# A change to a kernel

A Trainium2 kernel in raw Bass. Each change is traced through the code before it is run; then its result is given, and at the end why.

## The inputs

The reference program's inputs, by name, type and shape:

~~~text
x: float32 [2048, 256]
adj: float32 [2048, 2048]
L0_gnn_W: float32 [256, 256]
L0_gnn_b: float32 [256]
L0_ffn_w_rms1: float32 [256]
L0_ffn_w_rms2: float32 [256]
L0_ffn_W_in: float32 [256, 1024]
L0_ffn_conv_w: float32 [512, 1, 4]
L0_ffn_conv_b: float32 [512]
L0_ffn_W_x: float32 [512, 64]
L0_ffn_W_dt: float32 [32, 512]
L0_ffn_b_dt: float32 [512]
L0_ffn_A_log: float32 [512, 16]
L0_ffn_Dp: float32 [512]
L0_ffn_W_out: float32 [512, 256]
L0_ffn_W_gate: float32 [256, 8]
L0_ffn_W1: float32 [8, 256, 512]
L0_ffn_b1: float32 [8, 512]
L0_ffn_W2: float32 [8, 512, 256]
L0_ffn_b2: float32 [8, 256]
~~~

## The kernel

This version passes the check below. Parts that the changes do not touch are left out, as marked.

~~~python
import math
from contextlib import ExitStack
import concourse.bass as bass
from concourse import mybir
F32 = mybir.dt.float32
ALU = mybir.AluOpType
ACT = mybir.ActivationFunctionType
AX = mybir.AxisListType.X
P = 128
BLK = 512
EPS = 1e-5
SCAN_EPS = 1e-12
def await_ge(eng, sem, value):
    eng.wait_ge(sem, value)
    if not isinstance(value, int):
        eng.nop(nofuse=True)
class Steps:
    def __init__(self, eng, sem, start):
        self.eng, self.sem, self.n, self.start = eng, sem, 0, start
    def did(self, ins):
        ins.then_inc(self.sem, 1)
        self.n += 1
    def wait(self, back=0):
        await_ge(self.eng, self.sem, self.start + (self.n - back))
def build(nc, x, adj, gnn_w, gnn_b, w_rms1, w_rms2, w_in, conv_w, conv_b, w_x, w_dt, b_dt, a_log,
          d_skip, w_out, w_gate, w1, b1, w2, b2, out):
    L, D = x.shape
    DI = w_out.shape[0]
    NS = a_log.shape[1]
    DTR = w_dt.shape[0]
    NE = w_gate.shape[1]
    NT = L // P
    NB = L // BLK
    TB = BLK // P
    CD = D // P
    CI = DI // P
    XD = DTR + 2 * NS
    assert (CD, CI, TB, NB, NS, NE, XD) == (2, 4, 4, 4, 16, 8, 64)
    gnn_rows = nc.dram_tensor("gnn_rows", [L, D], F32, kind="Internal").ap()
    norm_rows = nc.dram_tensor("norm_rows", [L, D], F32, kind="Internal").ap()
    bc_rows = nc.dram_tensor("bc_rows", [2 * NS, L], F32, kind="Internal").ap()
# ... lines 42 to 44 left out
    with ctx:
        def sb(name, shape):
            return ctx.enter_context(nc.sbuf_tensor(name, shape, F32))
        def sem(name):
            return ctx.enter_context(nc.semaphore(name))
        arena = sb("arena", [P, NB, NT, BLK])
        U0, G0, D0, S0 = 0, CI, 2 * CI, 3 * CI
        low = sb("low", [P, 23040])
        def view(at, *dims):
            n = math.prod(dims)
            v = low[:, at:at + n]
            if len(dims) == 2:
                v = v.rearrange("p (a b) -> p a b", a=dims[0])
            elif len(dims) == 3:
                v = v.rearrange("p (a b c) -> p a b c", a=dims[0], b=dims[1])
            return v
# ... lines 61 to 64 left out
        normed = view(8192, TB, D)
        pre = view(9216, TB, D)
        gT = view(10240, CD, BLK)
        preT = view(11264, CD, BLK)
        stage = view(12288, CI, BLK + 4)
# ... lines 70 to 72 left out
        gb_bc = view(18944, D)
# ... lines 74 to 93 left out
        deg = sb("deg", [P, NT])
# ... lines 95 to 99 left out
        stats2 = sb("stats2", [P, TB, 6])
        mv2 = sb("mv2", [P, TB, 2])
        q = sb("q", [P, 2 * TB])
        qr = sb("qr", [P, 2 * TB])
        qt = sb("qt", [P, 2 * TB])
        VECS = 2 * CD + 3 * CI + NE * CI
        vec_rows = sb("vec_rows", [VECS, P])
        vecs = sb("vecs", [P, VECS])
        w1c, w2c = vecs[:, 0:CD], vecs[:, CD:2 * CD]
        cb, bdt, dp = (vecs[:, 2 * CD + i * CI:2 * CD + (i + 1) * CI] for i in range(3))
        B1 = 2 * CD + 3 * CI
        cw = sb("cw", [P, CI, 4])
# ... lines 112 to 126 left out
        ps = ctx.enter_context(nc.psum_tensor("ps", [P, 8, BLK], F32))
# ... lines 128 to 132 left out
        w_kept = sem("w_kept")
# ... lines 134 to 140 left out
        z_made = sem("z_made")
        gcn_done = sem("gcn_done")
        gT_kept = sem("gT_kept")
        wmm_done = sem("wmm_done")
        q_made = sem("q_made")
        q_rooted = sem("q_rooted")
        dve_b = sem("dve_b")
        x1_made = sem("x1_made")
        pre_made = sem("pre_made")
        pre_turned = sem("pre_turned")
        preT_kept = sem("preT_kept")
        inproj_done = sem("inproj_done")
        inproj_used = sem("inproj_used")
        conv_done = sem("conv_done")
# ... lines 155 to 157 left out
        dt_done = sem("dt_done")
        act_soft = sem("act_soft")
        soft_made = sem("soft_made")
        delta_made = sem("delta_made")
        dt_abs = sem("dt_abs")
        dt_relu = sem("dt_relu")
        rows_saved = sem("rows_saved")
# ... lines 165 to 208 left out
        NP_CHUNK = NS * 2
        HEAD = 4
        BODY = 6
        STEPS = (NS - HEAD) // BODY
        SLOTS = 4
        assert (HEAD + STEPS * BODY, STEPS * SLOTS, BODY * 2) == (NS, NE, SLOTS * 3)
        NX = 2 + NE
        CONSTS = 16
        def xrow_block(k):
            return low[:, bass.ds(k * (TB * D), TB * D)].rearrange("p (t d) -> p t d", t=TB)
        @block.sync
        def _(sync):
            def const(to, of):
                sync.dma_start(to, of).then_inc(consts_loaded, 16)
            sync.dma_start(xrow, x.rearrange("(t p) d -> p t d", p=P)).then_inc(x_loaded, 16)
            def load_adj(t, s, first):
                if not first:
                    await_ge(sync, row_summed, t - 3)
                    await_ge(sync, adj_turned, 4 * (t - 3))
                sync.dma_start(ring[:, s, :], adj_t[t, :, :]).then_inc(adj_loaded[s], 16)
            for s in range(4):
                load_adj(s, s, True)
# ... lines 231 to 248 left out
            def save(k):
                await_ge(sync, x1_made, k + 1)
                sync.dma_start(gnn_rows.rearrange("(k t p) d -> k p t d", p=P, t=TB)[k],
                               xrow_block(k)).then_inc(rows_saved, 16)
                await_ge(sync, pre_made, TB * (k + 1))
                sync.dma_start(norm_rows.rearrange("(k t p) d -> k p t d", p=P, t=TB)[k],
                               normed).then_inc(rows_saved, 16)
                await_ge(sync, xdbl_kept, k + 1)
                sync.dma_start(bc_rows.rearrange("n (k l) -> k n l", k=NB)[k],
                               xdbl[DTR:XD, :]).then_inc(bc_saved, 16)
            with sync.Fori(0, NB) as k:
                save(k)
            await_ge(sync, bc_saved, 16 * NB)
            await_ge(sync, rows_saved, 32 * NB)
            sync.wait_ge(phase_a, 4)
            def load_bc(c, n, s, first):
                if not first:
                    await_ge(sync, bu_made, NP_CHUNK * c + 2 * (n - 1))
                    await_ge(sync, weighted, NP_CHUNK * c + 2 * (n - 1))
                sync.dma_start(bc[:, s, :, :],
                               bc_rows.rearrange("(a n) (k l) -> k n a l", a=2, k=NB)[c, n]
                               .partition_broadcast(P)).then_inc(bc_loaded[s], 16)
            def load_rows(c, first):
                if not first:
                    await_ge(sync, out_saved, 16 * c)
                sync.dma_start(acc, norm_rows.rearrange("(k t p) d -> k p t d", p=P, t=TB)[c])\
                    .then_inc(normed_loaded, 16)
            def load_gnn(c):
                await_ge(sync, xm_turned, c + 1)
                sync.dma_start(xm, gnn_rows.rearrange("(k t p) d -> k p t d", p=P, t=TB)[c])\
                    .then_inc(gnn_loaded, 16)
            def store(c):
                await_ge(sync, acc_done, c + 1)
                sync.dma_start(out.rearrange("(k t p) d -> k p t d", p=P, t=TB)[c], acc)\
                    .then_inc(out_saved, 16)
            def head(c, first):
                for n in range(2):
                    load_bc(c, n, n, first)
                if not first:
                    store(c - 2)
                    load_rows(c - 1, False)
                for n in range(2, HEAD):
                    load_bc(c, n, n % 2, False)
            def rest(c):
                with sync.Fori(0, STEPS) as g:
                    for i in range(BODY):
                        load_bc(c, HEAD + BODY * g + i, i % 2, False)
# ... lines 296 to 312 left out
        def _(pool):
# ... lines 314 to 323 left out
            def b_times(c, n, s, hf, first):
                pair = NP_CHUNK * c + 2 * n + hf
                if hf == 0:
                    await_ge(pool, bc_loaded[s], 16 * (c * (NS // 2) + (n - s) // 2 + 1))
                if not first:
                    await_ge(pool, scanned, 2 * (pair - 1))
                pool.tensor_tensor(bu[:, hf, :, :],
                                   arena[:, c, S0 + 2 * hf:S0 + 2 * hf + 2, :],
                                   bc[:, s, 0:1, :].broadcast_to([P, 2, BLK]), ALU.mult)\
                    .then_inc(bu_made, 1)
            def add_up(c, n, hf):
                pair = NP_CHUNK * c + 2 * n + hf
                await_ge(pool, weighted, pair + 1)
                y = arena[:, c, U0 + 2 * hf:U0 + 2 * hf + 2, :]
                pool.tensor_tensor(y, y, yc[:, hf, :, :], ALU.add).then_inc(summed, 1)
# ... lines 339 to 356 left out
            def gate_y(c):
                await_ge(pool, summed, NP_CHUNK * (c + 1))
                pool.tensor_tensor(yg, arena[:, c, U0:U0 + CI, :], arena[:, c, G0:G0 + CI, :],
                                   ALU.mult).then_inc(yg_made, 1)
            chunk(0, True)
            with pool.Fori(1, NB) as c:
# ... lines 363 to 367 left out
        def _(pe):
# ... lines 369 to 375 left out
            ins.then_inc(w_turned, 1)
            pe.wait_ge(w_kept, 2)
            def turn_rows(t, s, first):
                pe.wait_ge(diag_added, t + 1)
                for b in range(4):
                    if not first:
                        pe.wait_ge(adj_kept, 4 * (t - 2) + b + 1)
                    for j in range(4):
                        ins = pe.transpose(ps[:, 4 * (s % 2) + b, j * P:(j + 1) * P],
                                           ring[:, s, (4 * b + j) * P:(4 * b + j + 1) * P], ident[:, :])
                    ins.then_inc(adj_turned, 1)
# ... lines 387 to 389 left out
                for s in range(4):
                    turn_rows(4 * it + s, s, False)
            S_, W_, T_, I_ = 0, 2, 4, 6
            def gcn(k, c):
                for j in range(NT):
                    ins = pe.matmul(ps[:, S_ + c, :], z[:, j, c * P:(c + 1) * P], arena[:, k, j, :],
                                    start=(j == 0), stop=(j == NT - 1))
                ins.then_inc(gcn_done, 1)
            pe.wait_ge(adj_kept, 4 * NT)
            pe.wait_ge(z_made, NT)
            gcn(0, 0)
            gcn(0, 1)
            def block_a(k, first, last):
                pe.wait_ge(gT_kept, 2 * (k + 1))
                for t in range(TB):
                    for c in range(CD):
                        ins = pe.matmul(ps[:, W_ + t // 2, (t % 2) * D:(t % 2 + 1) * D],
                                        gT[:, c, t * P:(t + 1) * P], wT[:, c, :],
                                        start=(c == 0 and t % 2 == 0), stop=(c == CD - 1),
                                        skip_group_check=True)
                    ins.then_inc(wmm_done, 1)
                if not last:
                    gcn(k + 1, 0)
                for t in range(TB):
                    pe.wait_ge(pre_made, TB * k + t + 1)
                    if t == 0 and not first:
                        pe.wait_ge(dt_relu, CI * k)
                    for c in range(CD):
                        ins = pe.transpose(ps[:, T_ + c, t * P:(t + 1) * P],
                                           pre[:, t, c * P:(c + 1) * P], ident[:, :])
                ins.then_inc(pre_turned, 1)
                pe.wait_ge(preT_kept, 2 * (k + 1))
                for m in range(2 * CI):
                    if m >= 2:
                        pe.wait_ge(inproj_used, 2 * CI * k + m - 1)
                    elif not first:
                        pe.wait_ge(dt_relu, CI * k)
                    for c in range(CD):
                        ins = pe.matmul(ps[:, I_ + m % 2, :], win_sb[:, c, m * P:(m + 1) * P],
                                        preT[:, c, :], start=(c == 0), stop=(c == CD - 1))
                    ins.then_inc(inproj_done, 1)
                if not last:
                    gcn(k + 1, 1)
                for c in range(CI):
                    pe.wait_ge(u_made, CI * k + c + 1)
                    ins = pe.matmul(ps[0:XD, W_, :], wx_sb[:, c, :], arena[:, k, U0 + c, :],
                                    start=(c == 0), stop=(c == CI - 1))
                ins.then_inc(xdbl_done, 1)
                pe.wait_ge(xdbl_kept, k + 1)
                for m in range(CI):
                    pe.matmul(ps[:, T_ + m, :], wdt_sb[0:DTR, m * P:(m + 1) * P], xdbl[0:DTR, :],
                              start=True, stop=True).then_inc(dt_done, 1)
            block_a(0, True, False)
            with pe.Fori(1, NB - 1) as k:
                block_a(k, False, False)
            block_a(NB - 1, False, True)
            pe.wait_ge(dt_done, CI * NB)
            pe.nop().then_inc(phase_a, 1)
            pe.wait_ge(phase_a, 4)
            O_, M_ = 4, 6
# ... lines 450 to 501 left out
            def second_layer(c, e, s, half):
                if half == 0:
                    pe.wait_ge(silu_made, 3 * (NE * c + e + 1))
                    pe.wait_ge(w2_loaded[s], 16 * (c * (NE // 2) + (e - s) // 2 + 1))
                pe.wait_ge(acc_made, TB * (NX * c + 1 + e) + 2 * half + 2)
                for t in range(2 * half, 2 * half + 2):
                    for m in range(CI):
                        ins = pe.matmul(ps[:, O_ + half, (t % 2) * D:(t % 2 + 1) * D],
                                        hT[:, s, m, t * P:(t + 1) * P], w2_sb[:, s, m * D:(m + 1) * D],
                                        start=(m == 0 and t % 2 == 0), stop=(m == CI - 1),
                                        skip_group_check=True)
                    ins.then_inc(exp_done, 1)
            def layers(c, e, s):
                first_layer(c, e, s, 0)
                second_layer(c, e - 1, 1 - s, 0)
                first_layer(c, e, s, 1)
                second_layer(c, e - 1, 1 - s, 1)
            def experts(c):
                for half in range(2):
                    first_layer(c, 0, 0, half)
                layers(c, 1, 1)
                with pe.Fori(1, NE // 2) as g:
                    for s in range(2):
                        layers(c, 2 * g + s, s)
                for half in range(2):
                    second_layer(c, NE - 1, 1, half)
# ... lines 528 to 533 left out
        def _(act):
            act.wait_ge(w_turned, 1)
            act.activation(wT, ps[:, 0, :].rearrange("p (a n) -> p a n", a=CD), ACT.Copy)\
                .then_inc(w_kept, 1)
            act.activation(vecs[:, :], ps[:, 1, 0:VECS], ACT.Copy).then_inc(w_kept, 1)
            def keep_rows(t, s):
                blk = (t - s) // 4 if isinstance(t, int) else t_block
                for b in range(4):
                    await_ge(act, adj_turned, 4 * t + b + 1)
                    act.activation(arena[:, blk, 4 * b:4 * b + 4, s * P:(s + 1) * P],
                                   ps[:, 4 * (s % 2) + b, :].rearrange("p (j i) -> p j i", j=4),
                                   ACT.Copy).then_inc(adj_kept, 1)
            t_block = 0
            for s in range(4):
                keep_rows(s, s)
            with act.Fori(1, NT // 4) as it:
                t_block = it
                for s in range(4):
                    keep_rows(4 * it + s, s)
            await_ge(act, row_summed, NT)
            act.wait_ge(pool_made, 6)
            act.activation(sa[:, :], rowsum[:, :], ACT.Sqrt).then_inc(roots_a, 1)
            act.wait_ge(dve_a, 1)
            act.activation(sb_[:, :], mv[:, :, 1], ACT.Sqrt, bias=eps_c[:, :]).then_inc(roots_a, 1)
            await_ge(act, consts_loaded, 16 * CONSTS)
            act.activation(amat[:, :, :], amat[:, :, :], ACT.Exp).then_inc(act_a, 1)
            act.wait_ge(act_a, 1)
            act.activation(ahalf[:, :, :], amat[:, :, :], ACT.Copy, scale=-0.5).then_inc(act_a, 1)
            act.wait_ge(act_a, 2)
            act.activation(amat[:, :, :], amat[:, :, :], ACT.Copy, scale=-1.0).then_inc(act_a, 1)
            S_, W_, T_, I_ = 0, 2, 4, 6
            def block_a(k, first):
                await_ge(act, gcn_done, 2 * k + 1)
                if not first:
                    await_ge(act, wmm_done, TB * k)
                act.activation(gT[:, 0, :], ps[:, S_, :], ACT.Copy).then_inc(gT_kept, 1)
                await_ge(act, q_made, k + 1)
                act.activation(qr[:, :], q[:, :], ACT.Sqrt).then_inc(q_rooted, 1)
                await_ge(act, pre_turned, k + 1)
                act.activation(preT[:, 0, :], ps[:, T_, :], ACT.Copy, scale=w1c[:, 0:1])\
                    .then_inc(preT_kept, 1)
                for m in range(CI):
                    await_ge(act, inproj_done, 2 * CI * k + m + 1)
                    if m == 0 and not first:
                        await_ge(act, conv_done, (CI + 1) * k + 1)
                    act.activation(stage[:, m, 3:3 + BLK], ps[:, I_ + m % 2, :], ACT.Copy)\
                        .then_inc(inproj_used, 1)
                for m in range(CI):
                    await_ge(act, inproj_done, 2 * CI * k + CI + m + 1)
                    act.activation(arena[:, k, G0 + m, :], ps[:, I_ + m % 2, :], ACT.Silu)\
                        .then_inc(inproj_used, 1)
                for m in range(CI):
                    await_ge(act, conv_done, (CI + 1) * k + m + 2)
                    act.activation(arena[:, k, U0 + m, :], arena[:, k, U0 + m, :], ACT.Silu,
                                   bias=cb[:, m:m + 1]).then_inc(u_made, 1)
                await_ge(act, xdbl_done, k + 1)
                if not first:
                    await_ge(act, bc_saved, 16 * k)
                act.activation(xdbl[0:XD, :], ps[0:XD, W_, :], ACT.Copy).then_inc(xdbl_kept, 1)
                for m in range(CI):
                    await_ge(act, dt_done, CI * k + m + 1)
                    act.activation(arena[:, k, D0 + m, :], ps[:, T_ + m, :], ACT.Abs,
                                   bias=bdt[:, m:m + 1]).then_inc(dt_abs, 1)
                dl = arena[:, k, D0:D0 + CI, :]
                await_ge(act, dt_abs, CI * (k + 1))
                act.activation(dl, dl, ACT.Exp, scale=-1.0).then_inc(act_soft, 1)
                await_ge(act, act_soft, k + 1)
                act.activation(dl, dl, ACT.Ln, bias=1.0).then_inc(soft_made, 1)
            block_a(0, True)
            with act.Fori(1, NB) as k:
                block_a(k, False)
            await_ge(act, soft_made, NB)
            act.activation(gmax[:, 0:1], eps_c[:, :], ACT.Exp).then_inc(phase_a, 1)
            act.wait_ge(phase_a, 4)
            act.wait_ge(act_a, 3)
            def load_w1(e, s):
                act.dma_start(w1_sb[:, s, :].rearrange("p (a n) -> p a n", a=CD),
                              w1.rearrange("e (a p) n -> e p a n", p=P)[e]).then_inc(w1_loaded[s], 16)
            def load_w2(e, s):
                act.dma_start(w2_sb[:, s, :].rearrange("p (a n) -> p a n", a=CI),
                              w2.rearrange("e (a p) n -> e p a n", p=P)[e]).then_inc(w2_loaded[s], 16)
            def decay(c, n, hf, first):
                pair = NP_CHUNK * c + 2 * n + hf
                if not first:
                    await_ge(act, weighted, pair - 1)
                for m in range(2 * hf, 2 * hf + 2):
                    act.activation(ps[:, m, :], arena[:, c, D0 + m, :], ACT.Exp,
                                   scale=amat[:, m, bass.ds(n, 1)]).then_inc(a_made, 1)
            def tanh(c, n, hf):
                for m in range(2 * hf, 2 * hf + 2):
                    act.activation(gate[:, hf, m % 2, :], rsum[:, m, :], ACT.Tanh,
                                   scale=ahalf[:, m, bass.ds(n, 1)], bias=-0.5 * math.log(SCAN_EPS))\
                        .then_inc(gate_made, 1)
            def hidden(c, e, s):
                count = NE * c + e
                for m in range(2, CI):
                    await_ge(act, hid_done, CI * count + m + 1)
                    act.activation(hT[:, s, m, :], ps[:, 6 + m % 2, :], ACT.Silu,
                                   bias=vecs[:, bass.ds(B1 + CI * e + m, 1)]).then_inc(silu_made, 1)
                await_ge(act, hid_read, count + 1)
                await_ge(act, hid_moved, count + 1)
                act.activation(hT[:, s, 0:2, :], hT[:, s, 0:2, :], ACT.Silu).then_inc(silu_made, 1)
            def start_expert(c, e, s):
                await_ge(act, hid_done, CI * (NE * c + e) + 2)
                load_w2(e, s)
                act.activation(hT[:, s, 1, :], ps[:, 7, :], ACT.Identity,
                               bias=vecs[:, bass.ds(B1 + CI * e + 1, 1)]).then_inc(hid_moved, 1)
            def squares(c):
                await_ge(act, v_made, c + 1)
                for t in range(TB):
                    act.activation(xm[:, t, :], acc[:, t, :], ACT.Square, accum_out=ss[:, t:t + 1])\
                        .then_inc(ss_made, 1)
                await_ge(act, ss_made, TB * (c + 1))
                act.activation(r2[:, :], ss[:, :], ACT.Sqrt, scale=1.0 / D, bias=eps_c[:, :])\
                    .then_inc(ss_rooted, 1)
            def keep_xmT(c):
                await_ge(act, xm_turned, c + 1)
                act.activation(xmT[:, 0, :], ps[:, 6, :], ACT.Copy, scale=w2c[:, 0:1])\
                    .then_inc(xmT_kept, 1)
            def gate_exp(c):
                await_ge(act, logit_made, c + 1)
                act.activation(gw[:, :, 1:], gw[:, :, 1:], ACT.Exp).then_inc(gexp_made, 1)
# ... lines 656 to 693 left out
            def expert(e, s, more):
                start_expert(c, e, s)
                hidden(c, e, s)
                if more:
                    load_w1(e + 2, s)
# ... lines 699 to 704 left out
        def _(dve):
# ... lines 706 to 713 left out
            def sum_rows(t, s, loaded):
                await_ge(dve, adj_loaded[s], 16 * loaded)
                d = ring[:, s, bass.ds(t * P, P)]
                dve.tensor_tensor(d, d, ident[:, :], ALU.add).then_inc(diag_added, 1)
                await_ge(dve, diag_added, t + 1)
                dve.tensor_reduce(rowsum[:, bass.ds(t, 1)], ring[:, s, :], AX, ALU.add)\
                    .then_inc(row_summed, 1)
# ... lines 721 to 727 left out
            def newton(st, y, v, tmp):
                st.did(dve.tensor_tensor(tmp, y, y, ALU.mult))
                st.wait()
                st.did(dve.tensor_tensor(tmp, tmp, v, ALU.mult))
                st.wait()
                st.did(dve.tensor_scalar(tmp, tmp, -0.5, 1.5, ALU.mult, ALU.add))
                st.wait()
                st.did(dve.tensor_tensor(y, y, tmp, ALU.mult))
                st.wait()
            dve.wait_ge(roots_a, 2)
            await_ge(dve, row_summed, NT)
            a.did(dve.reciprocal(deg[:, :], sa[:, :]))
            a.did(dve.reciprocal(zscale[:, :], sb_[:, :]))
            a.did(dve.tensor_scalar(sd_[:, :], mv[:, :, 1], EPS, None, ALU.add))
            a.wait()
            newton(a, deg[:, :], rowsum[:, :], sc_[:, :])
            newton(a, zscale[:, :], sd_[:, :], sc_[:, :])
            a.did(dve.tensor_tensor(zscale[:, :], zscale[:, :], deg[:, :], ALU.mult))
            a.wait()
            for t in range(NT):
                dve.tensor_scalar(z[:, t, :], xrow[:, t, :], mv[:, t, 0:1], zscale[:, t:t + 1],
                                  ALU.subtract, ALU.mult).then_inc(z_made, 1)
            dve.memset(stage[:, :, 0:3], 0.0).then_inc(conv_done, 1)
            S_, W_, T_, I_ = 0, 2, 4, 6
            def block_a(k, first):
                st = Steps(dve, dve_b, k * STEPS_A)
                await_ge(dve, gcn_done, 2 * k + 2)
                if not first:
                    await_ge(dve, wmm_done, TB * k)
                dve.tensor_copy(gT[:, 1, :], ps[:, S_ + 1, :]).then_inc(gT_kept, 1)
                if not first:
                    await_ge(dve, rows_saved, 32 * k)
                xb = xrow_block(k)
                for t in range(TB):
                    await_ge(dve, wmm_done, TB * k + 2 * (t // 2) + 2)
                    st.did(dve.scalar_tensor_tensor(
                        normed[:, t, :], ps[:, W_ + t // 2, (t % 2) * D:(t % 2 + 1) * D],
                        deg[:, bass.ds(TB * k + t, 1)], gb_bc, ALU.mult, ALU.add))
                for t in range(TB):
                    st.wait(TB - 1)
                    st.did(dve.scalar_tensor_tensor(
                        xb[:, t, :], normed[:, t, :], 0.0, xb[:, t, :], ALU.max, ALU.add))
                for t in range(TB):
                    st.wait(TB - 1)
                    st.did(dve.bn_stats(stats2[:, t, :], xb[:, t, :]))
                for t in range(TB):
                    st.wait(TB - 1)
                    st.did(dve.bn_aggr(mv2[:, t, :], stats2[:, t, :]))
                st.wait()
                st.did(dve.tensor_scalar(q[:, 0:TB], mv2[:, :, 1], EPS, None, ALU.add))
                st.wait()
                dve.scalar_tensor_tensor(q[:, TB:], q[:, 0:TB], EPS, mv2[:, :, 1], ALU.mult, ALU.add)\
                    .then_inc(q_made, 1)
                await_ge(dve, q_made, k + 1)
                dve.nop().then_inc(x1_made, 1)
                await_ge(dve, q_rooted, k + 1)
                st.did(dve.reciprocal(qr[:, :], qr[:, :]))
                st.wait()
                newton(st, qr[:, :], q[:, :], qt[:, :])
                for t in range(TB):
                    dve.tensor_scalar(pre[:, t, :], xb[:, t, :], mv2[:, t, 0:1],
                                      qr[:, TB + t:TB + t + 1], ALU.subtract, ALU.mult)
                    dve.tensor_scalar(normed[:, t, :], xb[:, t, :], mv2[:, t, 0:1], qr[:, t:t + 1],
                                      ALU.subtract, ALU.mult).then_inc(pre_made, 1)
                await_ge(dve, pre_turned, k + 1)
                dve.tensor_scalar(preT[:, 1, :], ps[:, T_ + 1, :], w1c[:, 1:2], None, ALU.mult)\
                    .then_inc(preT_kept, 1)
                for m in range(CI):
                    await_ge(dve, inproj_used, 2 * CI * k + m + 1)
                    o = arena[:, k, U0 + m, :]
                    st.did(dve.tensor_scalar(o, stage[:, m, 0:BLK], cw[:, m, 0:1], None, ALU.mult))
                    for j in range(1, 4):
                        st.wait()
                        ins = dve.scalar_tensor_tensor(o, stage[:, m, j:j + BLK], cw[:, m, j:j + 1],
                                                       o, ALU.mult, ALU.add)
                        if j < 3:
                            st.did(ins)
                        else:
                            ins.then_inc(conv_done, 1)
                await_ge(dve, conv_done, (CI + 1) * k + CI + 1)
                dve.tensor_copy(stage[:, :, 0:3], stage[:, :, BLK:BLK + 3]).then_inc(conv_done, 1)
                for m in range(CI):
                    await_ge(dve, dt_done, CI * k + m + 1)
                    await_ge(dve, dt_abs, CI * k + m + 1)
                    dve.tensor_scalar(arena[:, k, S0 + m, :], ps[:, T_ + m, :], bdt[:, m:m + 1], 0.0,
                                      ALU.add, ALU.max).then_inc(dt_relu, 1)
                await_ge(dve, soft_made, k + 1)
                await_ge(dve, dt_relu, CI * (k + 1))
                for m in range(CI):
                    d = arena[:, k, D0 + m, :]
                    st.did(dve.scalar_tensor_tensor(d, arena[:, k, S0 + m, :], 1.0, d, ALU.mult,
                                                    ALU.add, accum_out=tot[:, m, bass.ds(k, 1)]))
                for m in range(CI):
                    st.wait(CI - 1)
                    st.did(dve.scalar_tensor_tensor(arena[:, k, S0 + m, :], arena[:, k, D0 + m, :],
                                                    0.5, arena[:, k, U0 + m, :], ALU.mult, ALU.mult))
                await_ge(dve, xdbl_done, k + 1)
                for m in range(CI):
                    st.wait(CI - 1)
                    u = arena[:, k, U0 + m, :]
                    st.did(dve.tensor_scalar(u, u, dp[:, m:m + 1], None, ALU.mult))
                st.wait()
                dve.nop().then_inc(skip_made, 1)
                return st.n
            STEPS_A = 4 * TB + 1 + 1 + 4 + 3 * CI + 3 * CI
            assert block_a(0, True) == STEPS_A
            with dve.Fori(1, NB) as k:
                block_a(k, False)
            st = Steps(dve, dve_b, NB * STEPS_A)
            st.did(dve.memset(suffix[:, :, NB - 1], 0.0))
            for k in range(NB - 2, -1, -1):
                st.wait()
                st.did(dve.tensor_tensor(suffix[:, :, k], suffix[:, :, k + 1], tot[:, :, k + 1],
                                         ALU.add))
            st.wait()
            dve.nop().then_inc(delta_made, CI * NB)
            dve.nop().then_inc(phase_a, 1)
            dve.wait_ge(phase_a, 4)
            def make_r(c):
                dve.tensor_copy(gate_all, arena[:, c, D0:D0 + CI, :]).then_inc(dve_c, 1)
                dve.tensor_copy(rsum[:, :, BLK - 1:BLK], suffix[:, :, bass.ds(c, 1)])
                await_ge(dve, dve_c, c + 1)
                for m in range(CI):
                    ins = dve.tensor_tensor_scan(
                        rsum[:, m, 0:BLK - 1][:, ::-1], ones[:, 0:BLK - 1],
                        gate_all[:, m, 1:BLK][:, ::-1], suffix[:, m, bass.ds(c, 1)],
                        ALU.mult, ALU.add)
                    if m % 2:
                        ins.then_inc(r_made, 1)
# ... lines 857 to 869 left out
            def keep_carry(c, n, hf):
                pair = NP_CHUNK * c + 2 * n + hf
                await_ge(dve, gate_made, 2 * pair + 2)
                await_ge(dve, scanned, 2 * pair + 2)
                dve.tensor_copy(carry[:, 2 * hf:2 * hf + 2, bass.ds(n, 1)],
                                ps[:, 2 * hf:2 * hf + 2, BLK - 1:BLK]).then_inc(carried, 1)
            def guard(c, n, hf):
                pair = NP_CHUNK * c + 2 * n + hf
                h = ps[:, 2 * hf:2 * hf + 2, :]
                await_ge(dve, carried, pair + 1)
                dve.scalar_tensor_tensor(h, gate[:, hf, :, :], 1.0, h, ALU.add, ALU.mult)\
                    .then_inc(guarded, 1)
            def weigh(c, n, s, hf, first):
                pair = NP_CHUNK * c + 2 * n + hf
                await_ge(dve, guarded, pair + 1)
                if not first:
                    await_ge(dve, summed, pair - 1)
                dve.tensor_tensor(yc[:, hf, :, :], ps[:, 2 * hf:2 * hf + 2, :],
                                  bc[:, s, 1:2, :].broadcast_to([P, 2, BLK]), ALU.mult)\
                    .then_inc(weighted, 1)
            def add_norm(c):
                await_ge(dve, normed_loaded, 16 * (c + 1))
                await_ge(dve, mamba_done, c + 1)
                o = ps[:, 4:6, :].rearrange("p a (b d) -> p (a b) d", b=2)
                dve.tensor_tensor(acc, o, acc, ALU.add).then_inc(v_made, 1)
# ... lines 895 to 907 left out
            def keep_xmT(c):
                await_ge(dve, xm_turned, c + 1)
                dve.tensor_scalar(xmT[:, 1, :], ps[:, 7, :], w2c[:, 1:2], None, ALU.mult)\
                    .then_inc(xmT_kept, 1)
            def gate_logits(c, at):
                st = Steps(dve, dve_p, c * STEPS_P)
                st.n = at
                await_ge(dve, gate_done, c + 1)
                lg = ps[:, 4, 0:TB * NE].rearrange("p (t e) -> p t e", t=TB)
                st.did(dve.tensor_reduce(gmax[:, :], lg, AX, ALU.max))
                st.wait()
                dve.tensor_tensor(gw[:, :, 1:], lg, gmax[:, :].unsqueeze(2).broadcast_to([P, TB, NE]),
                                  ALU.subtract).then_inc(logit_made, 1)
                return st.n
# ... lines 922 to 937 left out
            def keep_hidden(c, e, s):
                await_ge(dve, hid_done, CI * (NE * c + e) + 1)
                dve.tensor_scalar(hT[:, s, 0, :], ps[:, 6, :], vecs[:, bass.ds(B1 + CI * e, 1)],
                                  None, ALU.add).then_inc(hid_read, 1)
            def await_mix(c, x, half):
                await_ge(dve, exp_done, TB * ((NE + 1) * c + x) + 2 * half + 2)
                await_ge(dve, acc_made, TB * (NX * c + x) + 2 * half + 2)
            def mix(c, x, t):
                dve.scalar_tensor_tensor(acc[:, t, :], ps[:, 4 + t // 2, (t % 2) * D:(t % 2 + 1) * D],
                                         gw[:, t, bass.ds(x, 1)], acc[:, t, :],
                                         ALU.mult, ALU.add).then_inc(acc_made, 1)
            def last_mix(c):
                for t in range(TB):
                    if t % 2 == 0:
                        await_mix(c, NE, t // 2)
                    mix(c, NE, t)
                await_ge(dve, acc_made, TB * NX * (c + 1))
                dve.nop().then_inc(acc_done, 1)
# ... lines 956 to 999 left out
            STEPS_P = 6 + 1 + 2
# ... lines 1001 to 1011 left out
            def expert(e, s):
                keep_hidden(c, e, s)
                for t in range(TB):
                    if t % 2 == 0:
                        await_mix(c, e, t // 2)
                    mix(c, e, t)
# ... lines 1018 to 1023 left out
_INS = ['x', 'adj', 'L0_gnn_W', 'L0_gnn_b', 'L0_ffn_w_rms1', 'L0_ffn_w_rms2', 'L0_ffn_W_in',
# ... lines 1025 to 1027 left out
def kernel(**inputs):
# ... lines 1029 to 1033 left out
    for name in _INS:
        a = np.ascontiguousarray(inputs[name])
        arrays[f"in_{name}"] = a
        args.append(nc.dram_tensor(f"in_{name}", a.shape, mybir.dt.from_np(a.dtype),
                                   kind="ExternalInput").ap())
    out = nc.dram_tensor("out_rows", inputs['x'].shape, F32, kind="ExternalOutput").ap()
# ... lines 1040 to 1043 left out
~~~

## The check

Each version is built for the chip and then run in the instruction-level simulator with its race detector on. The run must end, and the outputs must be finite and agree with the reference within bounds. A version can fail by a data race, a semaphore race, a deadlock, NaN or inf, wrong values, a read of memory that it has not written, or a refusal by the build. The simulator fills memory that was never written with NaN and refuses most reads of bytes that still belong to an earlier tile.

## Change 1, to the kernel above

~~~diff
--- before.py
+++ after.py
@@ -145,8 +145,10 @@
         q_made = sem("q_made")
         q_rooted = sem("q_rooted")
         dve_b = sem("dve_b")
+        dve_d = sem("dve_d")
         x1_made = sem("x1_made")
         pre_made = sem("pre_made")
+        normed_made = sem("normed_made")
         pre_turned = sem("pre_turned")
         preT_kept = sem("preT_kept")
         inproj_done = sem("inproj_done")
@@ -250,7 +252,7 @@
                 await_ge(sync, x1_made, k + 1)
                 sync.dma_start(gnn_rows.rearrange("(k t p) d -> k p t d", p=P, t=TB)[k],
                                xrow_block(k)).then_inc(rows_saved, 16)
-                await_ge(sync, pre_made, TB * (k + 1))
+                await_ge(sync, normed_made, TB * (k + 1))
                 sync.dma_start(norm_rows.rearrange("(k t p) d -> k p t d", p=P, t=TB)[k],
                                normed).then_inc(rows_saved, 16)
                 await_ge(sync, xdbl_kept, k + 1)
@@ -390,24 +392,28 @@
                 for s in range(4):
                     turn_rows(4 * it + s, s, False)
             S_, W_, T_, I_ = 0, 2, 4, 6
-            def gcn(k, c):
-                for j in range(NT):
+            def gcn(k, c, lo=0, hi=NT):
+                for j in range(lo, hi):
+                    if isinstance(k, int) and k == 0 and c == 0:
+                        pe.wait_ge(z_made, j + 1)
                     ins = pe.matmul(ps[:, S_ + c, :], z[:, j, c * P:(c + 1) * P], arena[:, k, j, :],
                                     start=(j == 0), stop=(j == NT - 1))
-                ins.then_inc(gcn_done, 1)
+                if hi == NT:
+                    ins.then_inc(gcn_done, 1)
             pe.wait_ge(adj_kept, 4 * NT)
-            pe.wait_ge(z_made, NT)
+            pe.wait_ge(w_kept, 2)
             gcn(0, 0)
             gcn(0, 1)
             def block_a(k, first, last):
-                pe.wait_ge(gT_kept, 2 * (k + 1))
-                for t in range(TB):
-                    for c in range(CD):
+                for c in range(CD):
+                    pe.wait_ge(gT_kept, 2 * k + c + 1)
+                    for t in range(TB):
                         ins = pe.matmul(ps[:, W_ + t // 2, (t % 2) * D:(t % 2 + 1) * D],
                                         gT[:, c, t * P:(t + 1) * P], wT[:, c, :],
                                         start=(c == 0 and t % 2 == 0), stop=(c == CD - 1),
                                         skip_group_check=True)
-                    ins.then_inc(wmm_done, 1)
+                        if c == CD - 1:
+                            ins.then_inc(wmm_done, 1)
                 if not last:
                     gcn(k + 1, 0)
                 for t in range(TB):
@@ -422,23 +428,25 @@
                 for m in range(2 * CI):
                     if m >= 2:
                         pe.wait_ge(inproj_used, 2 * CI * k + m - 1)
-                    elif not first:
-                        pe.wait_ge(dt_relu, CI * k)
                     for c in range(CD):
                         ins = pe.matmul(ps[:, I_ + m % 2, :], win_sb[:, c, m * P:(m + 1) * P],
                                         preT[:, c, :], start=(c == 0), stop=(c == CD - 1))
                     ins.then_inc(inproj_done, 1)
                 if not last:
-                    gcn(k + 1, 1)
+                    gcn(k + 1, 1, 0, NT // 2)
                 for c in range(CI):
                     pe.wait_ge(u_made, CI * k + c + 1)
                     ins = pe.matmul(ps[0:XD, W_, :], wx_sb[:, c, :], arena[:, k, U0 + c, :],
                                     start=(c == 0), stop=(c == CI - 1))
                 ins.then_inc(xdbl_done, 1)
+                if not last:
+                    gcn(k + 1, 1, NT // 2, 3 * NT // 4)
                 pe.wait_ge(xdbl_kept, k + 1)
                 for m in range(CI):
                     pe.matmul(ps[:, T_ + m, :], wdt_sb[0:DTR, m * P:(m + 1) * P], xdbl[0:DTR, :],
                               start=True, stop=True).then_inc(dt_done, 1)
+                if not last:
+                    gcn(k + 1, 1, 3 * NT // 4)
             block_a(0, True, False)
             with pe.Fori(1, NB - 1) as k:
                 block_a(k, False, False)
@@ -562,11 +570,26 @@
             act.wait_ge(act_a, 2)
             act.activation(amat[:, :, :], amat[:, :, :], ACT.Copy, scale=-1.0).then_inc(act_a, 1)
             S_, W_, T_, I_ = 0, 2, 4, 6
+            def softplus(k):
+                for m in range(CI):
+                    await_ge(act, dt_done, CI * k + m + 1)
+                    act.activation(arena[:, k, D0 + m, :], ps[:, T_ + m, :], ACT.Abs,
+                                   bias=bdt[:, m:m + 1]).then_inc(dt_abs, 1)
+            def softplus_rest(k):
+                dl = arena[:, k, D0:D0 + CI, :]
+                await_ge(act, dt_abs, CI * (k + 1))
+                act.activation(dl, dl, ACT.Exp, scale=-1.0).then_inc(act_soft, 1)
+                await_ge(act, act_soft, k + 1)
+                act.activation(dl, dl, ACT.Ln, bias=1.0).then_inc(soft_made, 1)
             def block_a(k, first):
+                if not first:
+                    softplus(k - 1)
                 await_ge(act, gcn_done, 2 * k + 1)
                 if not first:
                     await_ge(act, wmm_done, TB * k)
                 act.activation(gT[:, 0, :], ps[:, S_, :], ACT.Copy).then_inc(gT_kept, 1)
+                if not first:
+                    softplus_rest(k - 1)
                 await_ge(act, q_made, k + 1)
                 act.activation(qr[:, :], q[:, :], ACT.Sqrt).then_inc(q_rooted, 1)
                 await_ge(act, pre_turned, k + 1)
@@ -576,8 +599,9 @@
                     await_ge(act, inproj_done, 2 * CI * k + m + 1)
                     if m == 0 and not first:
                         await_ge(act, conv_done, (CI + 1) * k + 1)
-                    act.activation(stage[:, m, 3:3 + BLK], ps[:, I_ + m % 2, :], ACT.Copy)\
-                        .then_inc(inproj_used, 1)
+                    act.activation(stage[:, m, 3:3 + BLK], ps[:, I_ + m % 2, :], ACT.Copy)
+                    act.activation(arena[:, k, U0 + m, :], ps[:, I_ + m % 2, :], ACT.Copy,
+                                   scale=cw[:, m, 3:4]).then_inc(inproj_used, 1)
                 for m in range(CI):
                     await_ge(act, inproj_done, 2 * CI * k + CI + m + 1)
                     act.activation(arena[:, k, G0 + m, :], ps[:, I_ + m % 2, :], ACT.Silu)\
@@ -590,18 +614,11 @@
                 if not first:
                     await_ge(act, bc_saved, 16 * k)
                 act.activation(xdbl[0:XD, :], ps[0:XD, W_, :], ACT.Copy).then_inc(xdbl_kept, 1)
-                for m in range(CI):
-                    await_ge(act, dt_done, CI * k + m + 1)
-                    act.activation(arena[:, k, D0 + m, :], ps[:, T_ + m, :], ACT.Abs,
-                                   bias=bdt[:, m:m + 1]).then_inc(dt_abs, 1)
-                dl = arena[:, k, D0:D0 + CI, :]
-                await_ge(act, dt_abs, CI * (k + 1))
-                act.activation(dl, dl, ACT.Exp, scale=-1.0).then_inc(act_soft, 1)
-                await_ge(act, act_soft, k + 1)
-                act.activation(dl, dl, ACT.Ln, bias=1.0).then_inc(soft_made, 1)
             block_a(0, True)
             with act.Fori(1, NB) as k:
                 block_a(k, False)
+            softplus(NB - 1)
+            softplus_rest(NB - 1)
             await_ge(act, soft_made, NB)
             act.activation(gmax[:, 0:1], eps_c[:, :], ACT.Exp).then_inc(phase_a, 1)
             act.wait_ge(phase_a, 4)
@@ -749,68 +766,14 @@
                                   ALU.subtract, ALU.mult).then_inc(z_made, 1)
             dve.memset(stage[:, :, 0:3], 0.0).then_inc(conv_done, 1)
             S_, W_, T_, I_ = 0, 2, 4, 6
-            def block_a(k, first):
-                st = Steps(dve, dve_b, k * STEPS_A)
-                await_ge(dve, gcn_done, 2 * k + 2)
-                if not first:
-                    await_ge(dve, wmm_done, TB * k)
-                dve.tensor_copy(gT[:, 1, :], ps[:, S_ + 1, :]).then_inc(gT_kept, 1)
-                if not first:
-                    await_ge(dve, rows_saved, 32 * k)
-                xb = xrow_block(k)
-                for t in range(TB):
-                    await_ge(dve, wmm_done, TB * k + 2 * (t // 2) + 2)
-                    st.did(dve.scalar_tensor_tensor(
-                        normed[:, t, :], ps[:, W_ + t // 2, (t % 2) * D:(t % 2 + 1) * D],
-                        deg[:, bass.ds(TB * k + t, 1)], gb_bc, ALU.mult, ALU.add))
-                for t in range(TB):
-                    st.wait(TB - 1)
-                    st.did(dve.scalar_tensor_tensor(
-                        xb[:, t, :], normed[:, t, :], 0.0, xb[:, t, :], ALU.max, ALU.add))
-                for t in range(TB):
-                    st.wait(TB - 1)
-                    st.did(dve.bn_stats(stats2[:, t, :], xb[:, t, :]))
-                for t in range(TB):
-                    st.wait(TB - 1)
-                    st.did(dve.bn_aggr(mv2[:, t, :], stats2[:, t, :]))
-                st.wait()
-                st.did(dve.tensor_scalar(q[:, 0:TB], mv2[:, :, 1], EPS, None, ALU.add))
-                st.wait()
-                dve.scalar_tensor_tensor(q[:, TB:], q[:, 0:TB], EPS, mv2[:, :, 1], ALU.mult, ALU.add)\
-                    .then_inc(q_made, 1)
-                await_ge(dve, q_made, k + 1)
-                dve.nop().then_inc(x1_made, 1)
-                await_ge(dve, q_rooted, k + 1)
-                st.did(dve.reciprocal(qr[:, :], qr[:, :]))
-                st.wait()
-                newton(st, qr[:, :], q[:, :], qt[:, :])
-                for t in range(TB):
-                    dve.tensor_scalar(pre[:, t, :], xb[:, t, :], mv2[:, t, 0:1],
-                                      qr[:, TB + t:TB + t + 1], ALU.subtract, ALU.mult)
-                    dve.tensor_scalar(normed[:, t, :], xb[:, t, :], mv2[:, t, 0:1], qr[:, t:t + 1],
-                                      ALU.subtract, ALU.mult).then_inc(pre_made, 1)
-                await_ge(dve, pre_turned, k + 1)
-                dve.tensor_scalar(preT[:, 1, :], ps[:, T_ + 1, :], w1c[:, 1:2], None, ALU.mult)\
-                    .then_inc(preT_kept, 1)
-                for m in range(CI):
-                    await_ge(dve, inproj_used, 2 * CI * k + m + 1)
-                    o = arena[:, k, U0 + m, :]
-                    st.did(dve.tensor_scalar(o, stage[:, m, 0:BLK], cw[:, m, 0:1], None, ALU.mult))
-                    for j in range(1, 4):
-                        st.wait()
-                        ins = dve.scalar_tensor_tensor(o, stage[:, m, j:j + BLK], cw[:, m, j:j + 1],
-                                                       o, ALU.mult, ALU.add)
-                        if j < 3:
-                            st.did(ins)
-                        else:
-                            ins.then_inc(conv_done, 1)
-                await_ge(dve, conv_done, (CI + 1) * k + CI + 1)
-                dve.tensor_copy(stage[:, :, 0:3], stage[:, :, BLK:BLK + 3]).then_inc(conv_done, 1)
+            def relu(k):
                 for m in range(CI):
                     await_ge(dve, dt_done, CI * k + m + 1)
                     await_ge(dve, dt_abs, CI * k + m + 1)
                     dve.tensor_scalar(arena[:, k, S0 + m, :], ps[:, T_ + m, :], bdt[:, m:m + 1], 0.0,
                                       ALU.add, ALU.max).then_inc(dt_relu, 1)
+            def make_delta(k):
+                st = Steps(dve, dve_d, k * STEPS_D)
                 await_ge(dve, soft_made, k + 1)
                 await_ge(dve, dt_relu, CI * (k + 1))
                 for m in range(CI):
@@ -829,10 +792,80 @@
                 st.wait()
                 dve.nop().then_inc(skip_made, 1)
                 return st.n
-            STEPS_A = 4 * TB + 1 + 1 + 4 + 3 * CI + 3 * CI
+            def block_a(k, first):
+                st = Steps(dve, dve_b, k * STEPS_A)
+                if not first:
+                    relu(k - 1)
+                await_ge(dve, gcn_done, 2 * k + 2)
+                await_ge(dve, gT_kept, 2 * k + 1)
+                if not first:
+                    await_ge(dve, wmm_done, TB * k)
+                dve.tensor_copy(gT[:, 1, :], ps[:, S_ + 1, :]).then_inc(gT_kept, 1)
+                if not first:
+                    await_ge(dve, rows_saved, 32 * k)
+                xb = xrow_block(k)
+                for t in range(TB):
+                    await_ge(dve, wmm_done, TB * k + 2 * (t // 2) + 2)
+                    st.did(dve.scalar_tensor_tensor(
+                        normed[:, t, :], ps[:, W_ + t // 2, (t % 2) * D:(t % 2 + 1) * D],
+                        deg[:, bass.ds(TB * k + t, 1)], gb_bc, ALU.mult, ALU.add))
+                for t in range(TB):
+                    st.wait(TB - 1)
+                    st.did(dve.scalar_tensor_tensor(
+                        xb[:, t, :], normed[:, t, :], 0.0, xb[:, t, :], ALU.max, ALU.add))
+                for t in range(TB):
+                    st.wait(TB - 1)
+                    st.did(dve.bn_stats(stats2[:, t, :], xb[:, t, :]))
+                for t in range(TB):
+                    st.wait(TB - 1)
+                    st.did(dve.bn_aggr(mv2[:, t, :], stats2[:, t, :]))
+                st.wait()
+                st.did(dve.tensor_scalar(q[:, 0:TB], mv2[:, :, 1], EPS, None, ALU.add))
+                st.wait()
+                dve.scalar_tensor_tensor(q[:, TB:], q[:, 0:TB], EPS, mv2[:, :, 1], ALU.mult, ALU.add)\
+                    .then_inc(q_made, 1)
+                await_ge(dve, q_made, k + 1)
+                dve.nop().then_inc(x1_made, 1)
+                await_ge(dve, q_rooted, k + 1)
+                st.did(dve.reciprocal(qr[:, :], qr[:, :]))
+                st.wait()
+                newton(st, qr[:, :], q[:, :], qt[:, :])
+                for t in range(TB):
+                    dve.tensor_scalar(pre[:, t, :], xb[:, t, :], mv2[:, t, 0:1],
+                                      qr[:, TB + t:TB + t + 1], ALU.subtract, ALU.mult)\
+                        .then_inc(pre_made, 1)
+                for t in range(TB):
+                    dve.tensor_scalar(normed[:, t, :], xb[:, t, :], mv2[:, t, 0:1], qr[:, t:t + 1],
+                                      ALU.subtract, ALU.mult).then_inc(normed_made, 1)
+                await_ge(dve, pre_turned, k + 1)
+                dve.tensor_scalar(preT[:, 1, :], ps[:, T_ + 1, :], w1c[:, 1:2], None, ALU.mult)\
+                    .then_inc(preT_kept, 1)
+                for m0 in range(0, CI, 2):
+                    for j in range(3):
+                        for m in (m0, m0 + 1):
+                            if j == 0:
+                                await_ge(dve, inproj_used, 2 * CI * k + m + 1)
+                            else:
+                                st.wait(0 if j == 2 and m > m0 else 1)
+                            o = arena[:, k, U0 + m, :]
+                            ins = dve.scalar_tensor_tensor(o, stage[:, m, j:j + BLK],
+                                                           cw[:, m, j:j + 1], o, ALU.mult, ALU.add)
+                            if j < 2:
+                                st.did(ins)
+                            else:
+                                ins.then_inc(conv_done, 1)
+                await_ge(dve, conv_done, (CI + 1) * k + CI + 1)
+                dve.tensor_copy(stage[:, :, 0:3], stage[:, :, BLK:BLK + 3]).then_inc(conv_done, 1)
+                if not first:
+                    make_delta(k - 1)
+                return st.n
+            STEPS_A = 4 * TB + 1 + 1 + 4 + 2 * CI
+            STEPS_D = 3 * CI
             assert block_a(0, True) == STEPS_A
             with dve.Fori(1, NB) as k:
                 block_a(k, False)
+            relu(NB - 1)
+            assert make_delta(NB - 1) == STEPS_D
             st = Steps(dve, dve_b, NB * STEPS_A)
             st.did(dve.memset(suffix[:, :, NB - 1], 0.0))
             for k in range(NB - 2, -1, -1):
~~~

### Trace

**Step 1. The hunks in order.**
- New semaphores `dve_d` and `normed_made`.
- sync `save`: the `norm_rows` DMA waits `normed_made` at TB*(k+1) instead of `pre_made`.
- PE `gcn(k, c, lo, hi)`: partial ranges over j, with `z_made` waited per j for (0,0). Banks 0 and 1.
- PE `block_a`: the W matmuls run c outer, t inner, in banks 2 and 3, waiting `gT_kept` 2k+c+1.
- PE inproj: the `dt_relu` wait is removed (banks 6, 7). `gcn(k+1, 1)` becomes three parts around xdbl (bank 2) and dt (banks 4 to 7).
- ACT: Abs, and Exp/Ln, move into the next block as `softplus(k-1)` and `softplus_rest(k-1)`. The conv's tap 3 is now an ACT write to `arena[:, k, U0+m, :]`.
- DVE: `relu` and `make_delta` are delayed one block. The `pre` and `normed` loops are split, the conv is paired, a `gT_kept` wait is added, and the step constants are changed.

**Step 2. Does the save see finished `normed`?** Each of four `normed` writes increments `normed_made`, so block 0 ends at 4, block 1 at 8 and block 3 at 16. Sync waits 4, 8, 12, 16. The next block overwrites `normed` only after `rows_saved` 32*k. Both DMAs of each earlier block make exactly 32k, and the next block's first DMA needs `x1_made` k+1, which comes later. So no in-flight mixture can meet the wait. `pre_made` now sits on the `pre[:, t]` write itself, and PE waits TB*k+t+1, which matches.

**Step 3. First gcn.** `z_made` is incremented by DVE alone in t order, and `gcn(0,0)` waits j+1 before reading `z[:, j]`. `gcn(0,1)` comes after all 16. Banks 0 and 1 were last read by ACT for `wT`, `vecs` and the adjacency, closed by `w_kept` 2 and `adj_kept` 4*NT.

**Step 4. W matmuls and has_written.** Bank 2, quadrants 0 to 3: (c0,t0) has start and clears the whole bank's bits, writing columns 0:256. (c0,t1) has no start and finds clear bits at 256:512, so it overwrites. (c1,t0) and (c1,t1) then add. The start is not repeated between them, so the rule in the Trainium skill's PSUM page, that a second `first_mm` would drop an open partial sum, is not triggered. Bank 3 is alike with t=2,3. `wmm_done` rises only at c=1, four per block. DVE reads bank 2 at TB*k+2, while PE writes bank 3 only.
Was bank 2 free? ACT's xdbl read of block k-1 precedes `xdbl_kept` k, which PE waited. Bank 3 was read before `pre_made` of k-1.

**Step 5. Can `gT_kept` be met by the wrong increment?** PE at c=0 wants 2k+1. DVE first does `await_ge(dve, gT_kept, 2 * k + 1)`, so the odd count is always ACT's. The even count is DVE's, because ACT's next one waits `wmm_done` TB*(k+1), which needs c=1 finished. Values for k=0: 1, 2; k=1: 3, 4; k=3: 7, 8. Overwriting either half of gT waits `wmm_done` TB*k, after every read of it. No semaphore race is found.

**Step 6. The split gcn.** For k=0: j 0..7 after inproj, 8..11 after xdbl, 12..15 after dt. Start is at j=0 only, stop at 15, with `gcn_done` incremented only when hi is 16. Between the parts PE starts groups in banks 2 and 4 to 7, never bank 1, so its bits stay. `gcn_done` reads 1,2 initially, then 3 and 4 in block 0. ACT wants 2k+1=3 and DVE wants 2k+2=4. Bank 1's earlier reader was covered by the `gT_kept` 2k+2 wait. `arena[:, k+1]` is written only after inproj of k+1, in PE order behind this gcn.

**Step 7. The removed `dt_relu` wait.** Banks 6 and 7 are read by Abs and relu of block k-1. The transposes at t=0 still wait `dt_relu` CI*k, earlier on the same PE queue, and relu itself waits `dt_abs`. Both readers are finished before inproj.

**Step 8. Cycles from the delay?** ACT in block 1 starts with `dt_done` 1..4. PE reaches those after `xdbl_kept` 1, the end of ACT block 0. DVE `relu(0)` waits `dt_abs`, just produced. DVE then waits `gcn_done` 4 (the tail needs nothing more) and `gT_kept` 3. PE waits `gT_kept` 3 and 4, then `pre_made` and `dt_relu` 4, both already possible. ACT's `softplus_rest(0)` waits its own `dt_abs` 4, and `q_made` 2 follows from the W matmuls. DVE's end `make_delta(0)` needs `soft_made` 1 and `xdbl_done` 1, both earlier. The middle k=2 is the same shifted, and after the loop come `softplus(3)`, `softplus_rest(3)`, `relu(3)` and `make_delta(3)`. No cycle.
`save(k-1)` needs `xdbl_kept` k-1 for its predecessor, also earlier than DVE's wait on `rows_saved` 32k.

**Step 9. xdbl overwrite.** ACT once waited `dt_done` at block end before reusing `xdbl`. Now `softplus(k-1)` waits `dt_done` CI*k at the head of block k, before the write of xdbl, and `bc_saved` 16*k remains.

**Step 10. ACT conv tap.** `scale=cw[:, m, 3:4]` times the bank equals the old j=3 term, since `stage[:, m, 3:]` holds the same values. DVE adds j=0..2 in place. The pointer scale is a [P,1] SBUF operand, legal for ACTIVATE. Who writes `cw`? Its load is in lines left out; ACT waits all `16 * CONSTS` constants earlier, which covers it if it is a constant load.
The stage copy carries no increment, but the arena write behind it on ACT's strict FIFO does, and the engine-attached update covers it as the last of the pair. Both only read bank 6 or 7, and PE reuses it after `inproj_used`. Stage reuse waits `conv_done` 5k+1: 1 from the memset, five per block.

**Step 11. Paired conv waits.** With n=a at entry: j0 gives a+1 (m0), a+2 (m1). j1,m0 waits a+1; it makes a+3. j1,m1 waits a+2; it makes a+4. j2,m0 waits a+3; it increments `conv_done`, not the step count. j2,m1 waits a+4 with back 0. Every in-place read-after-write has its wait. `conv_done` order is m=0,1,2,3, matching ACT's 5k+m+2. The j=0 halo is the memset, or the earlier tail copy that ACT's `conv_done` wait covers before `inproj_used`.

**Step 12. Counts.** `STEPS_A`: 16+1+1+4+8=30, returned as st.n for block 0. `STEPS_D`: 4+4+4=12, returned by `make_delta`. `dve_b` ends at 120, where the suffix `Steps` starts. `tot` is complete through the final `dve_d` wait. Both constants exist before the first call.

**Step 13. Data of the delayed delta.** Abs, Exp and Ln touch D0 of k-1, relu writes S0 of k-1, and `make_delta` reads D0, S0 and U0 after `soft_made` and `dt_relu`. U0's Silu is earlier on ACT than `soft_made`. PE's last read of that U0 ends at `xdbl_done` k, waited before the dp multiply. Other waiters on `skip_made` may be in unseen lines; its count remains NB.

**Step 14. Weighing.** No fault was found in order, counts, bits or values. The riskiest new access is ACT's write of `arena[:, k, U0 + m, :]`, followed by DVE's in-place adds. It is closed by `await_ge(dve, inproj_used, 2 * CI * k + m + 1)`, and against gcn's reads by the `inproj_done` wait. The remaining doubt is the unseen load of `cw`. The forecast is a pass.

Verdict before the run: it passes the check (chance of passing: 88 in 100).

### Result

The version passed the check.

## Why change 1 passed

A near version failed with a data race:

~~~text
RaceCondition: Single-core race (core 0)
READ(arena) without proper synchronization with prior op WRITE(arena) which is DVE instruction #130, but this READ is only synchronized with DVE instructions through #129.
[cut]
~~~

From that version to this one:

~~~diff
--- before.py
+++ after.py
@@ -847,5 +847,5 @@
                                 await_ge(dve, inproj_used, 2 * CI * k + m + 1)
                             else:
-                                st.wait(1)
+                                st.wait(0 if j == 2 and m > m0 else 1)
                             o = arena[:, k, U0 + m, :]
                             ins = dve.scalar_tensor_tensor(o, stage[:, m, j:j + BLK],
~~~

The paired conv is the place that could most easily have broken. Let the step count be a on entry to a pair. At j == 0 the two writes raise it to a+1 and a+2, and at j == 1 to a+3 (m0) and a+4 (m0 + 1). At j == 2, m0 waits a+3, its own last write, but that instruction increments `conv_done`, so `st.n` stays a+4. For m0 + 1 a back of 1 would again wait a+3, while its input `o` was written by the step that makes a+4. `st.wait(0 if j == 2 and m > m0 else 1)` waits a+4 instead.

The near version has `st.wait(1)` there. Its message fits: a READ of arena after a WRITE by DVE instruction #130, synchronized only through #129. The message does not name the second instruction or the trip; likely #129 and #130 are the two j == 1 writes and the reader is the j == 2 add of m0 + 1. The missing count comes from the code. That this same-engine read-after-write needs synchronization, a wait or an explicit drain, follows from the message; the Trainium skill's VectorE page says for trn2 that such a read can be stale between two consecutive DVE ops with no semaphore between them, and that one intervening DVE op removes this. The near version on a chip: not run.

The trace in hindsight. The forecast was right. Step 11 decided it: its counts a+1 to a+4, "j2,m0 waits a+3" and "j2,m1 waits a+4 with back 0" recount correctly, and it notes that j2,m0 leaves the step count alone. Step 12 recounts too: 22 steps before the conv plus 8 in it give 30, and four blocks give 120.

Step 14 ranks ACT's write before the in-place adds as riskiest, whereas the near version broke in the chain of adds that step 11 had closed.

Step 10 left the unseen load of `cw` open and step 13 the unseen waiters on `skip_made`; the pass settles both for the simulator.

To carry over. When a dependent chain is interleaved over two slices and its last link increments another semaphore, recount each "back" distance for the second slice, since the step count no longer advances between the two.
